# A change to a kernel

A Trainium2 kernel in Tile for eight cores. Each change is traced through the code before it is run; then its result is given, and at the end why.

## The inputs

From the reference program:

~~~python
kernel_name = 'mk_xattn_ffn_d1_seqx_r4_c04711'
~~~

The reference program's inputs, by name, type and shape, before any split over the cores:

~~~text
x: bfloat16 [4, 512, 256]
ctx_1024: bfloat16 [4, 512, 256]
L0_xattn_Wq: bfloat16 [256, 256]
L0_xattn_bq: bfloat16 [256]
L0_xattn_Wk: bfloat16 [256, 256]
L0_xattn_bk: bfloat16 [256]
L0_xattn_Wv: bfloat16 [256, 256]
L0_xattn_bv: bfloat16 [256]
L0_xattn_Wo: bfloat16 [256, 256]
L0_xattn_bo: bfloat16 [256]
L0_ffn_w1: bfloat16 [1024, 256]
L0_ffn_b1: bfloat16 [1024]
L0_ffn_w2: bfloat16 [256, 1024]
L0_ffn_b2: bfloat16 [256]
~~~

## The kernel

This version passes the check below.

~~~python
import numpy as np
import concourse.bass as bass
import concourse.tile as tile
from concourse import mybir
from concourse.libnrt import (
    PhysicalAddress,
    get_dma_mask_from_physical,
    logical_to_physical_core_id,
)
from concourse.kernels.custom_comms.operand import DstId, remote_transfer
BF = mybir.dt.bfloat16
FP16 = mybir.dt.float16
F32 = mybir.dt.float32
ALU = mybir.AluOpType
ACT = mybir.ActivationFunctionType
AX = mybir.AxisListType
ENG = mybir.EngineType
ALL8 = ("core_a", "core_b", "hbm")
L = 512
MAGIC = 1536.0
def input_shard_spec():
    batch = (("core_a", "core_b"), None, None)
    return {
        "x": batch,
        "ctx_1024": batch,
        "L0_xattn_Wq": ("hbm", None),
        "L0_xattn_bq": ("hbm",),
        "L0_xattn_Wk": ("hbm", None),
        "L0_xattn_bk": ("hbm",),
        "L0_xattn_Wv": ("hbm", None),
        "L0_xattn_bv": ("hbm",),
        "L0_ffn_w1": (ALL8, None),
        "L0_ffn_w2": (None, ALL8),
    }
def _tables():
    p = np.arange(128)
    m = np.arange(128)
    fwd = np.zeros((128, 2, 2, 2, 128))
    for tt in range(2):
        t = (2 * p + tt)[:, None]
        for par in range(2):
            ang = 2 * np.pi * (((2 * m + par)[None, :] * t) % L) / L
            fwd[:, tt, par, 0] = np.cos(ang)
            fwd[:, tt, par, 1] = np.sin(ang)
        fwd[:, tt, 0, 1, 0] = (-1.0) ** t[:, 0]
    fwd /= 16.0
    inv = np.zeros((128, 2, 3, 256))
    tau = np.arange(256)[None, :]
    for par in range(2):
        ang = 2 * np.pi * (((2 * m + par)[:, None] * tau) % L) / L
        inv[:, 0, par] = 2 * np.cos(ang)
        inv[:, 1, par] = 2 * np.sin(ang)
    inv[0, 0, 0] = 1.0
    inv[0, 1, 0] = (-1.0) ** tau[0]
    inv[:, :, 2] = -inv[:, :, 1]
    ident = np.eye(128)
    head = (p[:, None] // 16 == np.arange(8)[None, :]).astype(float)
    ind = np.zeros((128, 4, 32))
    ind[:, 0] = np.concatenate([head, head, head, head], 1)
    ind[:, 1] = np.concatenate([head, -head, head, -head], 1)
    ind[:, 2:4] = -ind[:, 0:2]
    dm = np.zeros((128, 16))
    for h in range(8):
        dm[h, h] = dm[8 + h, h] = 0.5
        dm[h, 8 + h] = 0.5
        dm[8 + h, 8 + h] = -0.5
    row = np.zeros((128, 128))
    row[0, 0] = L / 16.0
    f16 = np.float16
    sel = np.zeros((128, 128))
    for h in range(8):
        sel[h, h::8] = 1.0
    e0 = np.zeros((128, 128))
    e0[0] = 1.0
    cst = np.concatenate([ident, np.zeros((128, 128)), ind.reshape(128, 128), dm, row, sel, e0], 1).astype(f16)
    cst[:, 128:256] = (np.eye(128).astype(np.uint16) * 0x3F80).view(f16)
    return fwd.reshape(128, 1024).astype(f16), inv.reshape(128, 1536).astype(f16), cst
def kernel(tc, ins, outs):
    nc = tc.nc
    with (
        tc.sbuf_pool(name="sb", bufs=1) as sb,
        tc.psum_pool(name="psA", bufs=2) as psA,
        tc.psum_pool(name="psB", bufs=3) as psB,
        tc.psum_pool(name="psC", bufs=2) as psC,
        tc.psum_pool(name="psF", bufs=1) as psF,
        tc.manual_schedule(engines={ENG.PE, ENG.DVE, ENG.Activation, ENG.Pool}),
    ):
        _body(tc, nc, ins, outs, sb, psA, psB, psC, psF)
def _body(tc, nc, ins, outs, sb, psA, psB, psC, psF):
    out = outs[0]
    fwd_np, inv_np, cst_np = _tables()
    fwd_d = nc.inline_tensor(fwd_np, name="dft_fwd")
    inv_d = nc.inline_tensor(inv_np, name="dft_inv")
    cst_d = nc.inline_tensor(cst_np, name="consts")
    NC = cst_np.shape[1]
    x_d, ctx_d = ins["x"], ins["ctx_1024"]
    V, S, G, T = nc.vector, nc.scalar, nc.gpsimd, nc.tensor
    def row(ap):
        return ap.unsqueeze(0)
    def t(shape, dt, name):
        return sb.tile(shape, dt, name=name)
    def pa(shape, dt, name):
        return psA.tile(shape, dt, name=name, tag="A")
    def pb(shape, dt, name):
        return psB.tile(shape, dt, name=name, tag="B")
    def pcc(shape, dt, name):
        return psC.tile(shape, dt, name=name, tag="C")
    x_sb = t([128, 4, 256], BF, "x_sb")
    c_sb = t([128, 4, 256], BF, "c_sb")
    fwd = t([128, 2, 2, 2, 128], FP16, "fwd")
    inv = t([128, 2, 3, 256], FP16, "inv")
    cst = t([128, NC], FP16, "cst")
    wkq = t([128, 2, 256], BF, "wkq")
    wv = t([128, 256], BF, "wv")
    wo = t([128, 2, 256], BF, "wo")
    w12 = t([128, 2, 256], BF, "w12")
    bqk = t([128, 3, 128], BF, "bqk")
    b2 = t([128, 256], BF, "b2")
    bo = t([128, 256], BF, "bo")
    b1 = t([128, 1024], BF, "b1")
    xo = t([128, 2, 256], BF, "xo")
    def half(ap, h):
        return ap[0, h * 256 : (h + 1) * 256, :].rearrange("(p t) d -> p (t d)", t=2)
    def hv(tl, h):
        return tl[:, 2 * h : 2 * h + 2, :].rearrange("p t d -> p (t d)")
    dma = nc.sync.dma_start
    dma(hv(x_sb, 0), half(x_d, 0))
    dma(hv(x_sb, 1), half(x_d, 1))
    dma(
        c_sb[:].rearrange("p (h t) d -> p h (t d)", h=2),
        ctx_d[0, :, :].rearrange("(h p t) d -> p h (t d)", h=2, t=2),
    )
    dma(fwd[:].rearrange("p a b c d -> p (a b c d)"), fwd_d[:, :])
    dma(cst[:], cst_d[:, :])
    dma(w12[:, 0], ins["L0_ffn_w1"][:, :])
    dma(w12[:, 1].rearrange("p (t f) -> p t f", t=2), ins["L0_ffn_w2"][:, :].rearrange("(t p) f -> p t f", p=128))
    dma(wkq[:, 0], ins["L0_xattn_Wk"][:, :])
    dma(wkq[:, 1], ins["L0_xattn_Wq"][:, :])
    dma(wv[:], ins["L0_xattn_Wv"][:, :].rearrange("(h k) d -> k h d", k=16))
    dma(wo[:], ins["L0_xattn_Wo"][:, :].rearrange("(t p) c -> p t c", p=128))
    dma(bqk[:, 1, :], row(ins["L0_xattn_bk"][:]).broadcast_to([128, 128]))
    dma(bqk[:, 0, :], row(ins["L0_xattn_bq"][:]).broadcast_to([128, 128]))
    dma(bqk[:, 2, :], row(ins["L0_xattn_bv"][:]).broadcast_to([128, 128]))
    dma(inv[:].rearrange("p a b c -> p (a b c)"), inv_d[:, :])
    pid = nc.sync.partition_id()
    dma(xo[:], x_d[0, bass.ds((pid % 2) * 256, 256), :].rearrange("(t p) d -> p t d", p=128))
    dma(bo[:], row(ins["L0_xattn_bo"][:]).broadcast_to([128, 256]))
    dma(b2[:], row(ins["L0_ffn_b2"][:]).broadcast_to([128, 256]))
    dma(b1[:], row(ins["L0_ffn_b1"][:]).broadcast_to([128, 1024]))
    id16 = cst[:, 0:128]
    ident = cst[:, 128:256].bitcast(BF)
    ind = cst[:, 256:384].rearrange("p (a b) -> p a b", a=4)
    dmask = cst[0:16, 384:400]
    dc0 = cst[:, 400:528]
    sel = cst[0:16, 528:656]
    ones0 = cst[:, 656:784]
    zf = t([128, 512], BF, "zf")
    V.memset(zf[:], 0.0)
    eps = t([128, 1], F32, "eps")
    V.memset(eps[:], 1e-5)
    warm = t([128, 1], F32, "warm")
    S.preload_act_table_set("natural_log_exp_and_others")
    ones_f = t([128, 128], F32, "ones_f")
    G.memset(ones_f[:], 1.0 / (1024 * 256))
    mcol = t([128, 1], BF, "mcol")
    G.memset(mcol[:], -1.0 / 256)
    self_ = t([16, 128], F32, "self")
    mhalf = t([128, 1], F32, "mhalf")
    G.memset(mhalf[:], -0.5)
    pf = psF.tile([128, 512], F32, name="pf")
    def fill(n, cols=512):
        for _ in range(n):
            T.matmul(pf[:, 0:cols], lhsT=zf[:, 0:128], rhs=zf[:, 0:cols], start=True, stop=True)
    absall = t([128, 8, 2], F32, "absall")
    wall = t([128, 8, 512], BF, "wall")
    oall = t([128, 2, 256], FP16, "oall")
    yall = t([128, 2, 8, 256], BF, "yall")
    cm = tc.collective(
        replica_groups=[list(range(8))],
        shared_outs=[absall[:], wall[:], oall[:], yall[:]],
        sems=6,
    )
    cc = cm.__enter__()
    s_abs, s_w, s_pair, s_y0, s_ya, s_yb = cc.sems
    st = t([128, 4, 6], F32, "st")
    mv = t([128, 4, 2], F32, "mv")
    lnv = t([128, 4], F32, "lnv")
    rstd = t([128, 4], F32, "rstd")
    V.bn_stats(st[:, 0, :], x_sb[:, 0, :])
    V.bn_stats(st[:, 1, :], x_sb[:, 1, :])
    V.bn_aggr(mv[:, 0, :], st[:, 0, :])
    V.bn_aggr(mv[:, 1, :], st[:, 1, :])
    V.bn_stats(st[:, 2, :], x_sb[:, 2, :])
    V.bn_stats(st[:, 3, :], x_sb[:, 3, :])
    V.bn_aggr(mv[:, 2, :], st[:, 2, :])
    V.bn_aggr(mv[:, 3, :], st[:, 3, :])
    for hh in range(2):
        r = slice(2 * hh, 2 * hh + 2)
        S.activation(lnv[:, r], mv[:, r, 1], ACT.Ln, bias=eps[:])
        S.activation(rstd[:, r], lnv[:, r], ACT.Exp, scale=-0.5)
    ce = t([128, 2, 256], FP16, "ce")
    cd = t([128, 2, 256], FP16, "cd")
    G.tensor_tensor(ce[:], c_sb[:, 0:2, :], c_sb[:, 2:4, :], ALU.add)
    G.tensor_tensor(cd[:], c_sb[:, 0:2, :], c_sb[:, 2:4, :], ALU.subtract)
    xn = t([128, 4, 256], FP16, "xn")
    for i in range(4):
        V.tensor_scalar(xn[:, i, :], x_sb[:, i, :], mv[:, i, 0:1], rstd[:, i : i + 1], ALU.subtract, ALU.mult)
    xe = t([128, 2, 256], FP16, "xe")
    xd = t([128, 2, 256], FP16, "xd")
    V.tensor_tensor(xe[:], xn[:, 0:2, :], xn[:, 2:4, :], ALU.add)
    V.tensor_tensor(xd[:], xn[:, 0:2, :], xn[:, 2:4, :], ALU.subtract)
    part = t([128, 2], F32, "part")
    junk = t([128, 256], BF, "junk")
    S.activation(junk[:], w12[:, 0], ACT.Abs, accum_out=part[:, 0:1])
    S.activation(junk[:], w12[:, 1], ACT.Abs, accum_out=part[:, 1:2])
    inc = cc.remote_dma_broadcast_einops(absall[:], part[:], remote_sem=s_abs, repeat="R p f -> S p R f")
    def dft_part(pp, par, src):
        for dt_ in range(2):
            for tt in range(2):
                T.matmul(
                    pp[dt_][:, :, par, :],
                    lhsT=src[:, tt, dt_ * 128 : (dt_ + 1) * 128],
                    rhs=fwd[:, tt, par, :, :],
                    start=tt == 0,
                    stop=tt == 1,
                )
    wT = t([128, 3, 2, 128], BF, "wT")
    fill(10)
    cfp = [pb([128, 2, 2, 128], F32, f"cf_ps{d}") for d in range(2)]
    xfp = [pcc([128, 2, 2, 128], F32, f"xf_ps{d}") for d in range(2)]
    dft_part(cfp, 0, ce)
    ps = pa([128, 2, 2, 128], BF, "ps_wT")
    for k in range(2):
        for d in range(2):
            T.transpose(ps[:, k, d, :], wkq[:, k, d * 128 : (d + 1) * 128], ident)
    S.copy(wT[:, 0:2], ps[:])
    dft_part(cfp, 1, cd)
    dft_part(xfp, 0, xe)
    dft_part(xfp, 1, xd)
    psv = pa([128, 2, 128], BF, "ps_wv")
    for d in range(2):
        T.transpose(psv[:, d, :], wv[:, d * 128 : (d + 1) * 128], ident)
    cf = t([128, 2, 2, 2, 128], FP16, "cf")
    S.copy(cf[:, 0], cfp[0][:])
    V.tensor_copy(cf[:, 1], cfp[1][:])
    cc.wait_inc(s_abs, inc, acquire=[absall[:]])
    xf = t([128, 2, 2, 2, 128], FP16, "xf")
    S.copy(xf[:, 0], xfp[0][:])
    S.copy(wT[:, 2], psv[:])
    tot = t([128, 2], F32, "tot")
    V.tensor_reduce(tot[:], absall[:].rearrange("p r k -> p k r"), AX.X, ALU.add)
    V.tensor_copy(xf[:, 1], xfp[1][:])
    def proj(f, k, cs, p):
        for dt_ in range(2):
            T.matmul(
                p[:],
                lhsT=wT[:, k, dt_, :],
                rhs=f[:, dt_, cs],
                start=dt_ == 0,
                stop=dt_ == 1,
            )
            if dt_ == 0 and cs == 0:
                T.matmul(
                    p[:, 0, 0:1],
                    lhsT=bqk[:, 1 - k, :],
                    rhs=dc0[:, 0:1],
                    start=False,
                    stop=False,
                    skip_group_check=True,
                )
    wop = t([128, 2, 256], BF, "wop")
    for j in range(2):
        for ct in range(2):
            G.tensor_copy(
                wop[:, j, ct * 128 : (ct + 1) * 128].rearrange("p (k h) -> p k h", h=8),
                wo[:, j, ct * 128 : (ct + 1) * 128].rearrange("p (h k) -> p k h", k=16),
            )
    K = t([128, 2, 2, 128], FP16, "K")
    KX = t([128, 2, 128], FP16, "KX")
    kf = [pb([128, 2, 128], F32, f"kf{cs}") for cs in range(2)]
    proj(cf, 0, 1, kf[1])
    proj(cf, 0, 0, kf[0])
    S.copy(K[:, 1], kf[1][:])
    S.copy(K[:, 0], kf[0][:])
    pm = pa([128, 2], F32, "pm")
    T.matmul(pm[:], lhsT=ones_f[:], rhs=tot[:], start=True, stop=True)
    def flat(ap):
        return ap.rearrange("p a b -> p (a b)")
    G.tensor_copy(KX[:, 0, 0:1], K[:, 1, 0, 0:1])
    G.memset(K[:, 1, 0, 0:1], 0.0)
    G.tensor_copy(flat(KX[:])[:, 1:256], flat(K[:, 0])[:, 1:256])
    qf = [pcc([128, 2, 128], F32, f"qf{cs}") for cs in range(2)]
    proj(xf, 1, 0, qf[0])
    proj(xf, 1, 1, qf[1])
    mw = t([128, 4], F32, "mw")
    V.tensor_scalar(mw[:, 0:2], pm[:], 1e-5, None, ALU.max)
    thr = t([128, 4], F32, "thr")
    V.tensor_scalar(thr[:, 0:2], mw[:, 0:2], 0.5, None, ALU.mult)
    V.tensor_scalar(thr[:, 2:4], mw[:, 0:2], -0.5, None, ALU.mult)
    qs = t([128, 2, 2, 128], FP16, "qs")
    P1 = t([128, 2, 2, 128], FP16, "P1")
    P2 = t([128, 2, 2, 128], FP16, "P2")
    V.tensor_tensor(P1[:, 0], qf[0][:], K[:, 0], ALU.mult)
    S.copy(qs[:, 1], qf[1][:])
    S.copy(qs[:, 0], qf[0][:])
    V.tensor_tensor(P1[:, 1], qs[:, 1], K[:, 1], ALU.mult)
    V.tensor_tensor(P2[:, 1], qs[:, 1], KX[:], ALU.mult)
    V.tensor_tensor(P2[:, 0], qs[:, 0], K[:, 1], ALU.mult)
    vf = [pb([128, 2, 128], F32, f"vf{cs}") for cs in range(2)]
    for cs in range(2):
        for par in range(2):
            dc = cs == 0 and par == 0
            for dt_ in range(2):
                T.matmul(
                    vf[cs][:, par, :],
                    lhsT=cf[:, dt_, cs, par, :],
                    rhs=wT[:, 2, dt_, :],
                    start=dt_ == 0,
                    stop=dt_ == 1 and not dc,
                )
            if dc:
                T.matmul(
                    vf[cs][:, par, :],
                    lhsT=dc0,
                    rhs=bqk[:, 2, :].rearrange("p (h k) -> p k h", k=16),
                    start=False,
                    stop=True,
                )
    Vv = t([128, 2, 2, 128], FP16, "Vv")
    VX = t([128, 2, 128], FP16, "VX")
    S.copy(Vv[:, 0], vf[0][:])
    S.copy(Vv[:, 1], vf[1][:])
    xb = t([128, 2, 256], F32, "xb")
    G.tensor_tensor(xb[:], xo[:], bo[:].unsqueeze(1).broadcast_to([128, 2, 256]), ALU.add)
    xm = t([128, 2], F32, "xm")
    xc0 = t([128, 2, 256], FP16, "xc0")
    for i in range(2):
        S.activation(junk[:], xb[:, i], ACT.Copy, scale=-1.0 / 256, accum_out=xm[:, i : i + 1])
    for i in range(2):
        S.activation(xc0[:, i], xb[:, i], ACT.Identity, bias=xm[:, i : i + 1])
    G.tensor_copy(VX[:], Vv[:, 0])
    G.tensor_copy(VX[0:1, 0, :], Vv[0:1, 1, 0, :])
    G.memset(Vv[0:1, 1, 0, :], 0.0)
    pP = pa([128, 2, 2, 32], F32, "pP")
    for cs, P in ((0, P1), (1, P2)):
        for par in range(2):
            for j in range(2) if cs == 0 else (1, 0):
                T.matmul(
                    pP[:, cs, par, :],
                    lhsT=P[:, j, par, :],
                    rhs=ind[:, par + (2 if cs and j == 0 else 0), :],
                    start=j == cs,
                    stop=j == 1 - cs,
                )
    Psb = t([128, 2, 2, 32], FP16, "Psb")
    SC = 256.0 / (L * 16)
    gt = t([128, 2, 256], BF, "gt")
    lt = t([128, 2, 256], BF, "lt")
    qw = t([128, 2, 256], BF, "qw")
    def compare(k):
        V.tensor_scalar(lt[:, k], w12[:, k], thr[:, 2 + k : 3 + k], None, ALU.is_lt)
        V.tensor_scalar(gt[:, k], w12[:, k], thr[:, k : k + 1], None, ALU.is_gt)
    compare(0)
    fill(1)
    V.tensor_scalar(Psb[:], pP[:], SC, None, ALU.mult)
    compare(1)
    V.tensor_tensor(qw[:].rearrange("p a b -> p (a b)"), gt[:].rearrange("p a b -> p (a b)"), lt[:].rearrange("p a b -> p (a b)"), ALU.subtract)
    corr = pa([32, 256], F32, "corr")
    order = [(0, 0), (0, 1), (1, 0), (1, 1)]
    for n, (cs, par) in enumerate(order):
        T.matmul(corr[:], lhsT=Psb[:, cs, par, :], rhs=inv[:, cs, par, :], start=n == 0, stop=n == 3)
    pw = pa([128, 4, 128], BF, "pw12")
    for k in range(4):
        T.transpose(pw[:, k, :], qw[:, k // 2, (k % 2) * 128 : (k % 2) * 128 + 128], ident)
    qwT = t([128, 512], BF, "qwT")
    S.copy(qwT[:], pw[:].rearrange("p a b -> p (a b)"))
    inc = cc.remote_dma_broadcast_einops(wall[:], qwT[:], remote_sem=s_w, repeat="R p f -> S p R f")
    pwo = pcc([128, 2, 256], BF, "pwo")
    pwm = pcc([128, 2], F32, "pwm")
    for ct in range(2):
        for j in range(2):
            T.transpose(pwo[:, ct, j * 128 : (j + 1) * 128], wop[:, j, ct * 128 : (ct + 1) * 128], ident)
    for ct in range(2):
        for j in range(2):
            T.matmul(pwm[:, ct : ct + 1], lhsT=wop[:, j, ct * 128 : (ct + 1) * 128], rhs=mcol[:], start=j == 0, stop=j == 1)
    fill(3)
    V.tensor_copy(self_[:], sel)
    v16 = t([32, 16], F32, "v16")
    v8 = t([32, 8], F32, "v8")
    V.max(v16[:, 0:8], corr[:])
    swap = [(i ^ 8) for i in range(32)]
    V.stream_shuffle(v16[:, 8:16], v16[:, 0:8], swap)
    nb = t([32, 1], F32, "nb")
    V.tensor_reduce(nb[:], v16[:], AX.X, ALU.max, negate=True)
    V.max(v8[:], v16[:])
    Ex = t([16, 256], FP16, "Ex")
    S.activation(Ex[:], corr[0:16, :], ACT.Exp, bias=nb[0:16, :])
    E6 = t([16, 6], F32, "E6")
    ssum = t([16, 1], F32, "ssum")
    S.activation(E6[:], v8[0:16, 0:6], ACT.Exp, bias=nb[0:16, :], accum_out=ssum[:])
    W = t([16, 256], FP16, "W")
    V.scalar_tensor_tensor(W[:], corr[0:16, :], v8[0:16, 5:6], Ex[:], ALU.is_ge, ALU.mult)
    woT = t([128, 2, 256], BF, "woT")
    woC = t([128, 2, 256], FP16, "woC")
    wom = t([128, 2], F32, "wom")
    S.copy(wom[:], pwm[:])
    S.copy(woT[:], pwo[:])
    for ct in range(2):
        S.activation(woC[:, ct], pwo[:, ct], ACT.Identity, bias=wom[:, ct : ct + 1])
    pW = pa([128, 2, 16], F32, "pW")
    for tt in range(2):
        T.matmul(pW[:, tt, :], lhsT=W[:].rearrange("h (p t) -> h t p", t=2)[:, tt, :], rhs=dmask, start=True, stop=True)
    WT = t([128, 2, 16], FP16, "WT")
    V.tensor_copy(WT[:], pW[:])
    pF = pa([128, 2, 2, 8], F32, "pF")
    for cs in range(2):
        for par in range(2):
            for tt in range(2):
                T.matmul(
                    pF[:, cs, par, :],
                    lhsT=fwd[:, tt, par, cs, :],
                    rhs=WT[:, tt, par * 8 : par * 8 + 8],
                    start=tt == 0,
                    stop=tt == 1,
                )
    prs = pa([128, 1], F32, "prs")
    T.matmul(prs[:], lhsT=self_[:], rhs=ssum[:], start=True, stop=True)
    fill(2)
    Fs = t([128, 2, 2, 8], FP16, "Fs")
    V.tensor_copy(Fs[:], pF[:])
    PA = t([128, 2, 2, 128], FP16, "PA")
    PB = t([128, 2, 2, 128], FP16, "PB")
    RI = t([128, 2, 2, 128], FP16, "RI")
    def hk(ap):
        return ap.rearrange("p a (k h) -> p a k h", h=8)
    def bc(cs):
        return Fs[:, cs].unsqueeze(2).broadcast_to([128, 2, 16, 8])
    V.tensor_tensor(hk(PA[:, 0]), hk(Vv[:, 0]), bc(0), ALU.mult)
    V.tensor_tensor(hk(PB[:, 0]), hk(Vv[:, 1]), bc(1), ALU.mult)
    G.tensor_tensor(hk(PB[:, 1]), hk(VX[:]), bc(1), ALU.mult)
    V.tensor_tensor(hk(PA[:, 1]), hk(Vv[:, 1]), bc(0), ALU.mult)
    V.tensor_tensor(RI[:, 0], PA[:, 0], PB[:, 0], ALU.subtract)
    rc = t([128, 1], F32, "rc")
    V.reciprocal(rc[:], prs[:])
    V.tensor_tensor(RI[:, 1], PA[:, 1], PB[:, 1], ALU.add)
    osb = t([128, 2, 256], FP16, "osb")
    po = [pcc([128, 256], F32, f"po{hf}") for hf in range(2)]
    for cs in range(2):
        for hf in range(2):
            for par in range(2):
                T.matmul(
                    po[hf][:],
                    lhsT=RI[:, cs, par, :],
                    rhs=inv[:, cs, par + (hf if par else 0), :],
                    start=cs + par == 0,
                    stop=cs + par == 2,
                )
    S.activation(osb[:, 0], po[0][:], ACT.Copy, scale=rc[:])
    V.tensor_scalar(osb[:, 1], po[1][:], rc[:], None, ALU.mult)
    S.preload_act_table_set("gelu_and_others")
    for arm in tc.SwitchCoreId([ENG.Pool], n=128):
        me = arm.logical % 8
        node = arm.node_id_4 & 1
        transfers = []
        taken = 0
        for hf in (0, 1):
            pd = logical_to_physical_core_id(arm.logical - me % 2 + hf, node, trn_type="TRN2")
            to = PhysicalAddress.from_phys(pd)
            free = get_dma_mask_from_physical(arm.pa.phys, pd) & ~taken
            eng = [e for e in range(16) if free >> e & 1][:8]
            mask = sum(1 << e for e in eng)
            taken |= mask
            assert len(eng) == 8
            transfers.append(
                remote_transfer(
                    dst_ids=[DstId(rid=to.rid, pnc=to.pnc)],
                    dma_engine_mask=mask,
                    remote_sem=s_pair.sem,
                    src=osb[:, hf],
                    dst=oall[:, me % 2],
                )
            )
        cc.remote_dma_fused(transfers)
    cc.wait_inc(s_pair, 16, acquire=[oall[:]])
    cc.wait_inc(s_w, inc, acquire=[wall[:]])
    xc = [pcc([128, 256], F32, f"xc{i}") for i in range(2)]
    xs = [pb([128, 256], F32, f"xs{i}") for i in range(2)]
    xr = pb([128, 2, 256], F32, "xr")
    def head(p, i):
        T.matmul(p[:], lhsT=id16, rhs=xc0[:, i, :], start=True, stop=False)
    def heads(p, i):
        for s in range(2):
            T.matmul(p[:], lhsT=oall[:, s, i * 128 : (i + 1) * 128], rhs=woC[:, s, :], start=False, stop=s == 1)
    for i in range(2):
        head(xs[i], i)
        head(xc[i], i)
    fill(6)
    for i in range(2):
        heads(xs[i], i)
        heads(xc[i], i)
    for i in range(2):
        T.matmul(xr[:, i], lhsT=ones0, rhs=bo[:], start=True, stop=False)
        T.matmul(xr[:, i], lhsT=ones0, rhs=b2[:], start=False, stop=False)
        T.matmul(xr[:, i], lhsT=ident, rhs=xo[:, i, :], start=False, stop=False)
        for s in range(2):
            T.matmul(xr[:, i], lhsT=oall[:, s, i * 128 : (i + 1) * 128], rhs=woT[:, s, :], start=False, stop=s == 1)
    fill(2)
    xqT = t([128, 2, 2, 128], BF, "xqT")
    x1b = t([128, 2, 256], F32, "x1b")
    xsq = t([128, 256], BF, "xsq")
    mx = [t([128, 8], F32, f"mx_{i}") for i in range(2)]
    q16 = [t([128, 256], FP16, f"q16_{i}") for i in range(2)]
    xq = [t([128, 256], BF, f"xq_{i}") for i in range(2)]
    def var(i):
        S.activation(xsq[:], xs[i][:], ACT.Square, accum_out=mx[i][:, 1:2])
        G.tensor_scalar(mx[i][:, 2:3], mx[i][:, 1:2], (1.0 + 1e-5) / 256, 1e-10, ALU.mult, ALU.add)
        G.tensor_tensor(mx[i][:, 3:4], mx[i][:, 2:3], mhalf[:], ALU.pow)
    def amax(i):
        V.tensor_reduce(mx[i][:, 0:1], xc[i][:], AX.X, ALU.max, apply_absolute_value=True)
    def step(i):
        V.tensor_scalar(mx[i][:, 4:5], mx[i][:, 0:1], 1e-10, 1.0 / 127.0, ALU.max, ALU.mult)
    def inv_step(i):
        V.reciprocal(mx[i][:, 5:6], mx[i][:, 4:5])
    def quant(i):
        V.tensor_scalar(q16[i][:], xc[i][:], mx[i][:, 5:6], MAGIC, ALU.mult, ALU.add)
    def deq(i):
        V.scalar_tensor_tensor(mx[i][:, 6:7], mx[i][:, 4:5], mx[i][:, 3:4], mw[:, 0:1], ALU.mult, ALU.mult)
    def scaled(i):
        V.tensor_scalar(xq[i][:], q16[i][:], -MAGIC, mx[i][:, 6:7], ALU.add, ALU.mult)
    px = [pa([128, 2, 128], BF, f"px_{i}") for i in range(2)]
    def turn(i):
        for d in range(2):
            T.transpose(px[i][:, d, :], xq[i][:, d * 128 : (d + 1) * 128], ident)
        S.copy(xqT[:, i], px[i][:])
    var(0)
    var(1)
    amax(0)
    step(0)
    amax(1)
    inv_step(0)
    step(1)
    quant(0)
    inv_step(1)
    deq(0)
    scaled(0)
    quant(1)
    deq(1)
    scaled(1)
    S.copy(x1b[:].rearrange("p a b -> p (a b)"), xr[:].rearrange("p a b -> p (a b)"))
    ph = {}
    def bias1(i, n):
        ph[i, n] = pb([128, 512], F32, f"ph_{i}{n}")
        T.matmul(ph[i, n][:], lhsT=ones0, rhs=b1[:, n * 512 : (n + 1) * 512], start=True, stop=False)
    bias1(0, 0)
    bias1(0, 1)
    turn(0)
    h = t([128, 2, 1024], BF, "h")
    am = t([128, 2, 8], F32, "am")
    sq = t([128, 1024], BF, "sq")
    hq = t([128, 2, 1024], FP16, "hq")
    hT = t([128, 2, 8, 128], BF, "hT")
    y = t([128, 2, 256], BF, "y")
    pt = {}
    def ffn1(i, n):
        for d in range(2):
            T.matmul(
                ph[i, n][:],
                lhsT=xqT[:, i, d, :],
                rhs=wall[:, 4 * n : 4 * n + 4, d * 128 : (d + 1) * 128],
                start=False,
                stop=d == 1,
            )
        S.activation(h[:, i, n * 512 : (n + 1) * 512], ph[i, n][:], ACT.Gelu)
    FLOOR = 1e-5 * 1e-5**0.5
    def absmax(i, n):
        V.tensor_reduce(am[:, i, n : n + 1], h[:, i, n * 512 : (n + 1) * 512], AX.X, ALU.max, apply_absolute_value=True)
        if n == 0:
            V.tensor_scalar(am[:, i, 2:3], am[:, i, 0:1], FLOOR, None, ALU.max)
    def scale(i):
        V.tensor_scalar(am[:, i, 3:4], am[:, i, 1:2], am[:, i, 2:3], 1.0 / 127.0, ALU.max, ALU.mult)
        V.reciprocal(am[:, i, 4:5], am[:, i, 3:4])
        V.tensor_scalar(hq[:, i], h[:, i], am[:, i, 4:5], MAGIC, ALU.mult, ALU.add)
    def transposes(i):
        pt[i] = [pa([128, 3, 128], FP16, f"pt_{i}0"), pa([128, 5, 128], FP16, f"pt_{i}1")]
        for f in range(8):
            p = pt[i][0][:, f, :] if f < 3 else pt[i][1][:, f - 3, :]
            T.transpose(p, hq[:, i, f * 128 : (f + 1) * 128], id16)
    def ffn2(i):
        py = pcc([128, 256], F32, f"py_{i}")
        for f in range(8):
            T.matmul(py[:], lhsT=hT[:, i, f, :], rhs=wall[:, f, 256:512], start=f == 0, stop=f == 7)
        return py
    def rms_a(i):
        S.activation(sq[:], h[:, i], ACT.Square, accum_out=am[:, i, 5:6])
    def rms_b(i):
        G.tensor_scalar(am[:, i, 5:6], am[:, i, 5:6], 1.0 / 1024.0, 1e-5, ALU.mult, ALU.add)
        G.tensor_tensor(am[:, i, 6:7], am[:, i, 5:6], mhalf[:], ALU.pow)
        G.tensor_tensor(am[:, i, 6:7], am[:, i, 6:7], am[:, i, 3:4], ALU.mult)
        G.tensor_tensor(am[:, i, 7:8], am[:, i, 6:7], mw[:, 1:2], ALU.mult)
    ov = out[:, :, :].rearrange("b (s i p) d -> p i (b s) d", s=2, i=2)
    def gather(i, pieces):
        for arm in tc.SwitchCoreId([ENG.Pool, ENG.SP], n=256):
            me = arm.logical % 8
            node = arm.node_id_4 & 1
            phys = [logical_to_physical_core_id(arm.logical - me + r, node, trn_type="TRN2") for r in range(8)]
            to = PhysicalAddress.from_phys(phys[0])
            masks = [get_dma_mask_from_physical(q, phys[0]) for q in phys]
            if not me:
                nc.sync.dma_start(ov[:, i, 0], y[:, i])
            for r, sem in pieces:
                if me:
                    cc.remote_dma_fused(
                        [
                            remote_transfer(
                                dst_ids=[DstId(rid=to.rid, pnc=to.pnc)],
                                dma_engine_mask=masks[me],
                                remote_sem=sem.sem,
                                src=y[r, i],
                                dst=yall[r, i, me],
                            )
                        ]
                    )
                else:
                    cc.wait_inc(sem, sum(bin(m).count("1") for m in masks[1:]), acquire=[yall[r, i]])
                    nc.sync.dma_start(ov[r, i, 1:8], yall[r, i, 1:8])
    bias1(1, 0)
    ffn1(0, 0)
    turn(1)
    ffn1(0, 1)
    bias1(1, 1)
    rms_a(0)
    ffn1(1, 0)
    ffn1(1, 1)
    absmax(0, 0)
    absmax(0, 1)
    scale(0)
    transposes(0)
    rms_b(0)
    absmax(1, 0)
    S.activation(hT[:, 0, 0:3], pt[0][0][:], ACT.Copy, bias=-MAGIC)
    V.tensor_scalar(hT[:, 0, 3:8], pt[0][1][:], -MAGIC, None, ALU.add)
    rms_a(1)
    absmax(1, 1)
    scale(1)
    py0 = ffn2(0)
    transposes(1)
    S.activation(hT[:, 1, 0:3], pt[1][0][:], ACT.Copy, bias=-MAGIC)
    V.scalar_tensor_tensor(y[:, 0], py0[:], am[:, 0, 7:8], x1b[:, 0], ALU.mult, ALU.add)
    V.tensor_scalar(hT[:, 1, 3:8], pt[1][1][:], -MAGIC, None, ALU.add)
    rms_b(1)
    gather(0, [(slice(0, 128), s_y0)])
    py1 = ffn2(1)
    V.scalar_tensor_tensor(y[:, 1], py1[:], am[:, 1, 7:8], x1b[:, 1], ALU.mult, ALU.add)
    gather(1, [(slice(0, 64), s_ya), (slice(64, 128), s_yb)])
    cm.__exit__(None, None, None)
~~~

## The check

Each version is built for the chip and then run in the instruction-level simulator with its race detector on. The run must end, and the outputs must be finite and agree with the reference within bounds. A version can fail by a data race, a semaphore race, a deadlock, NaN or inf, wrong values, a read of memory that it has not written, or a refusal by the build. The simulator fills memory that was never written with NaN and refuses most reads of bytes that still belong to an earlier tile. Tile gives a tile its slot at its first write; tiles of one tag take their slots in the order in which the code first writes them, while other ready work may be reordered; a deadlock over slots is found when the kernel is built.

## Change 1, to the kernel above

~~~diff
--- before.py
+++ after.py
@@ -178,10 +178,10 @@
     cm = tc.collective(
         replica_groups=[list(range(8))],
         shared_outs=[absall[:], wall[:], oall[:], yall[:]],
-        sems=6,
+        sems=5,
     )
     cc = cm.__enter__()
-    s_abs, s_w, s_pair, s_y0, s_ya, s_yb = cc.sems
+    s_abs, s_w, s_pair, s_y0, s_y1 = cc.sems
     st = t([128, 4, 6], F32, "st")
     mv = t([128, 4, 2], F32, "mv")
     lnv = t([128, 4], F32, "lnv")
@@ -246,10 +246,10 @@
     cc.wait_inc(s_abs, inc, acquire=[absall[:]])
     xf = t([128, 2, 2, 2, 128], FP16, "xf")
     S.copy(xf[:, 0], xfp[0][:])
-    S.copy(wT[:, 2], psv[:])
     tot = t([128, 2], F32, "tot")
     V.tensor_reduce(tot[:], absall[:].rearrange("p r k -> p k r"), AX.X, ALU.add)
     V.tensor_copy(xf[:, 1], xfp[1][:])
+    V.tensor_copy(wT[:, 2], psv[:])
     def proj(f, k, cs, p):
         for dt_ in range(2):
             T.matmul(
@@ -334,10 +334,6 @@
     G.tensor_tensor(xb[:], xo[:], bo[:].unsqueeze(1).broadcast_to([128, 2, 256]), ALU.add)
     xm = t([128, 2], F32, "xm")
     xc0 = t([128, 2, 256], FP16, "xc0")
-    for i in range(2):
-        S.activation(junk[:], xb[:, i], ACT.Copy, scale=-1.0 / 256, accum_out=xm[:, i : i + 1])
-    for i in range(2):
-        S.activation(xc0[:, i], xb[:, i], ACT.Identity, bias=xm[:, i : i + 1])
     G.tensor_copy(VX[:], Vv[:, 0])
     G.tensor_copy(VX[0:1, 0, :], Vv[0:1, 1, 0, :])
     G.memset(Vv[0:1, 1, 0, :], 0.0)
@@ -383,7 +379,7 @@
     for ct in range(2):
         for j in range(2):
             T.matmul(pwm[:, ct : ct + 1], lhsT=wop[:, j, ct * 128 : (ct + 1) * 128], rhs=mcol[:], start=j == 0, stop=j == 1)
-    fill(3)
+    fill(5)
     V.tensor_copy(self_[:], sel)
     v16 = t([32, 16], F32, "v16")
     v8 = t([32, 8], F32, "v8")
@@ -407,6 +403,10 @@
     S.copy(woT[:], pwo[:])
     for ct in range(2):
         S.activation(woC[:, ct], pwo[:, ct], ACT.Identity, bias=wom[:, ct : ct + 1])
+    for i in range(2):
+        S.activation(junk[:], xb[:, i], ACT.Copy, scale=-1.0 / 256, accum_out=xm[:, i : i + 1])
+    for i in range(2):
+        S.activation(xc0[:, i], xb[:, i], ACT.Identity, bias=xm[:, i : i + 1])
     pW = pa([128, 2, 16], F32, "pW")
     for tt in range(2):
         T.matmul(pW[:, tt, :], lhsT=W[:].rearrange("h (p t) -> h t p", t=2)[:, tt, :], rhs=dmask, start=True, stop=True)
@@ -425,7 +425,7 @@
                 )
     prs = pa([128, 1], F32, "prs")
     T.matmul(prs[:], lhsT=self_[:], rhs=ssum[:], start=True, stop=True)
-    fill(2)
+    fill(4)
     Fs = t([128, 2, 2, 8], FP16, "Fs")
     V.tensor_copy(Fs[:], pF[:])
     PA = t([128, 2, 2, 128], FP16, "PA")
@@ -494,7 +494,7 @@
     for i in range(2):
         head(xs[i], i)
         head(xc[i], i)
-    fill(6)
+    fill(3)
     for i in range(2):
         heads(xs[i], i)
         heads(xc[i], i)
@@ -504,7 +504,6 @@
         T.matmul(xr[:, i], lhsT=ident, rhs=xo[:, i, :], start=False, stop=False)
         for s in range(2):
             T.matmul(xr[:, i], lhsT=oall[:, s, i * 128 : (i + 1) * 128], rhs=woT[:, s, :], start=False, stop=s == 1)
-    fill(2)
     xqT = t([128, 2, 2, 128], BF, "xqT")
     x1b = t([128, 2, 256], F32, "x1b")
     xsq = t([128, 256], BF, "xsq")
@@ -531,18 +530,21 @@
     def turn(i):
         for d in range(2):
             T.transpose(px[i][:, d, :], xq[i][:, d * 128 : (d + 1) * 128], ident)
-        S.copy(xqT[:, i], px[i][:])
+        if i == 0:
+            S.copy(xqT[:, i], px[i][:])
+        else:
+            V.tensor_copy(xqT[:, i], px[i][:])
     var(0)
     var(1)
     amax(0)
     step(0)
-    amax(1)
     inv_step(0)
-    step(1)
     quant(0)
-    inv_step(1)
     deq(0)
     scaled(0)
+    amax(1)
+    step(1)
+    inv_step(1)
     quant(1)
     deq(1)
     scaled(1)
@@ -595,8 +597,7 @@
     def rms_b(i):
         G.tensor_scalar(am[:, i, 5:6], am[:, i, 5:6], 1.0 / 1024.0, 1e-5, ALU.mult, ALU.add)
         G.tensor_tensor(am[:, i, 6:7], am[:, i, 5:6], mhalf[:], ALU.pow)
-        G.tensor_tensor(am[:, i, 6:7], am[:, i, 6:7], am[:, i, 3:4], ALU.mult)
-        G.tensor_tensor(am[:, i, 7:8], am[:, i, 6:7], mw[:, 1:2], ALU.mult)
+        G.tensor_scalar(am[:, i, 7:8], am[:, i, 6:7], am[:, i, 3:4], mw[:, 1:2], ALU.mult, ALU.mult)
     ov = out[:, :, :].rearrange("b (s i p) d -> p i (b s) d", s=2, i=2)
     def gather(i, pieces):
         for arm in tc.SwitchCoreId([ENG.Pool, ENG.SP], n=256):
@@ -625,25 +626,25 @@
                     nc.sync.dma_start(ov[r, i, 1:8], yall[r, i, 1:8])
     bias1(1, 0)
     ffn1(0, 0)
+    ffn1(0, 1)
     turn(1)
-    ffn1(0, 1)
     bias1(1, 1)
-    rms_a(0)
     ffn1(1, 0)
     ffn1(1, 1)
+    rms_a(0)
     absmax(0, 0)
     absmax(0, 1)
     scale(0)
+    rms_b(0)
     transposes(0)
-    rms_b(0)
     absmax(1, 0)
     S.activation(hT[:, 0, 0:3], pt[0][0][:], ACT.Copy, bias=-MAGIC)
-    V.tensor_scalar(hT[:, 0, 3:8], pt[0][1][:], -MAGIC, None, ALU.add)
-    rms_a(1)
+    S.activation(hT[:, 0, 3:8], pt[0][1][:], ACT.Copy, bias=-MAGIC)
     absmax(1, 1)
     scale(1)
     py0 = ffn2(0)
     transposes(1)
+    rms_a(1)
     S.activation(hT[:, 1, 0:3], pt[1][0][:], ACT.Copy, bias=-MAGIC)
     V.scalar_tensor_tensor(y[:, 0], py0[:], am[:, 0, 7:8], x1b[:, 0], ALU.mult, ALU.add)
     V.tensor_scalar(hT[:, 1, 3:8], pt[1][1][:], -MAGIC, None, ALU.add)
@@ -651,5 +652,5 @@
     gather(0, [(slice(0, 128), s_y0)])
     py1 = ffn2(1)
     V.scalar_tensor_tensor(y[:, 1], py1[:], am[:, 1, 7:8], x1b[:, 1], ALU.mult, ALU.add)
-    gather(1, [(slice(0, 64), s_ya), (slice(64, 128), s_yb)])
+    gather(1, [(slice(0, 128), s_y1)])
     cm.__exit__(None, None, None)
~~~

### Trace

1. The diff, hunk by hunk.
- `sems=5`: `s_ya, s_yb` become one `s_y1`.
- `wT[:, 2]` from `psv` (tag A) moves from `S.copy` to `V.tensor_copy`, after `xf[:, 1]`.
- The `xm`/`xc0` block (SBUF `junk`, `xb`, `xm`, `xc0`) moves on S to after `woC`.
- Fill counts change: 3→5, 2→4, 6→3, and one `fill(2)` goes. All write `pf` (tag of psF, one bank).
- `turn(1)` copies `px[1]` on V instead of S.
- `amax(1)`, `step(1)`, `inv_step(1)` move after `scaled(0)` on V.
- `rms_b` merges two G multiplies into one `tensor_scalar` with two [128,1] scalars.
- In the tail, `ffn1(0, 1)` precedes `turn(1)`, `rms_a(0)` and `rms_a(1)` move later, `rms_b(0)` moves before `transposes(0)`, and `hT[:, 0, 3:8]` moves from V to S.
- `gather(1, ...)` has one piece of 128 rows on `s_y1`.

2. Semaphores. `cc.sems` unpacks five names from `sems=5`. Does any line still name `s_ya` or `s_yb`? The only use was the last `gather`, now `[(slice(0, 128), s_y1)]`. A sender with `me`=1..7 runs one `remote_dma_fused` with `src=y[r, i]`, `dst=yall[r, i, me]`, on `masks[me]`. Core 0 waits on the sum of bit counts over `masks[1:]`, once. First sender `me`=1, middle 4 and last 7 each contribute the bits of their own mask, so the total matches exactly when all seven have landed. `s_y0` serves only i=0 and `s_y1` only i=1, so increments of one gather cannot meet the wait of the other. Rows 0..127 of `y[:, 1]` are all sent and all stored by `ov[r, i, 1:8]`; row group 0 goes through `ov[:, i, 0]`. Coverage is complete.

3. `wT[:, 2]` on V. `psv` is [128,2,128] BF, and the destination slice has the same shape and dtype; the Trainium skill's PSUM page allows VectorE to read PSUM of any dtype. Who reads `wT[:, 2]`? Only the `vf` matmuls, traced after `proj`, and `wT` is a tile whose accesses are tracked. Could the slot cycle? Tag A with two slots goes `ps`, `psv`, `pm`, `pP`, `corr`, `pw`, `pW`, `pF`, `prs`, `px_0`, `px_1`, then the four `pt`. `pm` can take the slot of `ps`, freed by `S.copy(wT[:, 0:2], ps[:])`. `pP` needs `psv` gone. V runs `tot`, `xf[:, 1]`, `wT[:, 2]`, and only then `mw`, which needs `pm`. Nothing that V does before `wT[:, 2]` waits for `pm` or `pP`. No cycle.

4. The moved `xm`/`xc0` block. `xb` is written by `G.tensor_tensor(xb[:], ...)` earlier. `xm` is written by accumulate before `bias=xm[:, i : i + 1]` reads it. Is `xc0` read before the new place? Its sole reader is `head`, in the loop after `cc.wait_inc(s_w, ...)`, later than the new writer. `junk` was last used for the `Abs` sums and is scratch. S at that point has finished `Ex`, `E6`, `wom`, `woT`, `woC`; the block precedes the gelu table preload, and Copy and Identity are filler functions in every set. The result is the same arithmetic.

5. Fill matmuls. Each writes `pf[:, 0:cols]` from `zf`, which `V.memset(zf[:], 0.0)` fills. Nothing reads `pf`. The counts alter time only.

6. V's reordered quantisation. For i=0: `amax`, `step`, `inv_step`, `quant`, `deq`, `scaled`. `deq(0)` reads `mx[0][:, 3:4]` from G, which needs column 2 and S's `var(0)`. S runs `var(0)`, `var(1)` before anything depending on V. For i=1 the order is `amax`, `step`, `inv_step`, `quant`, `deq`, `scaled`: column 0, then 4, then 5, then `q16`, then 6, each written before its read. `xc[1]` is held longer by V, so does `py_1` starve? `py_0` and `py_1` come long after `quant(1)` on V. The order closes.

7. Tag B in the tail. Slots go `xs0`, `xs1`, `xr`, then `ph_00`, `ph_01`, `ph_10`, `ph_11`. `ph_00` and `ph_01` need the two `var` reads; `ph_10` needs `x1b`'s copy on S, traced before the biases. `bias1(1, 1)` needs `ph_00` freed by the gelu of `ffn1(0, 0)`, which stands earlier on S. PE order is `bias1(1, 0)`, `ffn1(0, 0)`, `ffn1(0, 1)`, two transposes into `px_1`, `bias1(1, 1)`, `ffn1(1, 0)`. Of `xqT`, `ffn1(0, *)` needs only `xqT[:, 0]`, copied on S in `turn(0)`, before any gelu. `ffn1(1, *)` needs V's copy of `px[1]`, and V reaches it after `scaled(1)` with nothing else in front. No ring forms.

8. Tag A in the tail. `pt_00` and `pt_01` need `px_0` (S copy) and `px_1` (V copy) released. V's copy precedes `absmax(0, 0)`, hence `scale(0)`, hence `hq[:, 0]`. `transposes(1)` needs both S reads of `pt[0]`. On S those come after the four gelus and `rms_a(0)`, and before `rms_a(1)`; they wait only for `transposes(0)`. V meanwhile runs `absmax(1, 0)`, `absmax(1, 1)`, `scale(1)` from gelu outputs. PE runs `ffn2(0)`, fed by both S copies, then `transposes(1)`. S then does `rms_a(1)`, `hT[:, 1, 0:3]`; V does `y[:, 0]`, then `hT[:, 1, 3:8]`. All edges point forward in the text.

9. `hT[:, 0, 3:8]` on S: `ACT.Copy, bias=-MAGIC` on five FP16 blocks. The 0:3 part uses the identical form; the values are integers near 1536 within ±127, so the fp32 subtraction is exact and BF holds the integers. The transposed blocks are 128 wide with unit step, so every 2-byte pair fills an aligned word, as the PSUM page of the Trainium skill asks.

10. `rms_b`. The old pair was am6·am3, then ·mw1. The new `G.tensor_scalar(am7, am6, am3, mw1, mult, mult)` gives the same product in the same order. Both scalars are F32 [128,1] in SBUF, with no PSUM operand for Pool. Whether Pool takes two pointer scalars the Trainium skill does not say; the immediate form is already used on Pool. Are writers earlier? am5 comes from `rms_a(i)`: traced before `rms_b(0)` and before `rms_b(1)`. am3 comes from `scale(i)`, also earlier for both. `mw` is written far earlier. Consecutive Pool steps read only their own partitions, so each Q7 core reads what it wrote. `y[:, 0]` reads am7 after `rms_b(0)`; `y[:, 1]` after `rms_b(1)`.

11. Weighing. No fault was followed to a failure. The riskiest new access is the V read of `px[1]`, whose slot `pt` reuses; it closes because `V.tensor_copy(xqT[:, i], px[i][:])` stands before `scale(0)` on V. A residual doubt is Pool's two-pointer `tensor_scalar`. The forecast is that the version will pass.

Verdict before the run: it passes the check (chance of passing: 88 in 100).

### Result

The version passed the check.

## Why change 1 passed

A near version read memory that it had not written, or went out of bounds:

~~~text
concourse.bass_interp.WorkerFailure: Worker process crashed during simulation: 1 (exit code 1), 2 (exit code 1), 3 (exit code 1), 4 (exit code 1), 5 (exit code 1), 6 (exit code 1), 7 (exit code 1), 8 (exit code 1)
Worker 1 raised RuntimeError: Attempt to read data for sbuf tensor am_635 (id: 90) accessed memory that's uninitialized
(The other workers' errors are in this exception's `raised`, and on stderr.)
~~~

From that version to this one:

~~~diff
--- before.py
+++ after.py
@@ -598,6 +598,5 @@
         G.tensor_scalar(am[:, i, 5:6], am[:, i, 5:6], 1.0 / 1024.0, 1e-5, ALU.mult, ALU.add)
         G.tensor_tensor(am[:, i, 6:7], am[:, i, 5:6], mhalf[:], ALU.pow)
-        G.tensor_tensor(am[:, i, 6:7], am[:, i, 6:7], am[:, i, 3:4], ALU.mult)
-        G.tensor_tensor(am[:, i, 7:8], am[:, i, 6:7], mw[:, 1:2], ALU.mult)
+        G.tensor_scalar(am[:, i, 7:8], am[:, i, 6:7], am[:, i, 3:4], mw[:, 1:2], ALU.mult, ALU.mult)
     ov = out[:, :, :].rearrange("b (s i p) d -> p i (b s) d", s=2, i=2)
     def gather(i, pieces):
@@ -634,8 +633,8 @@
     ffn1(1, 1)
     rms_a(0)
-    rms_b(0)
     absmax(0, 0)
     absmax(0, 1)
     scale(0)
+    rms_b(0)
     transposes(0)
     absmax(1, 0)
~~~

The risk lies in `rms_b(0)`, which the change moves ahead of `transposes(0)`. It reads `am[:, i, 3:4]`, and only `scale(i)` writes that column, with `V.tensor_scalar(am[:, i, 3:4], ...)`. Here the order is `rms_a(0)`, `absmax(0, 0)`, `absmax(0, 1)`, `scale(0)`, `rms_b(0)`, so every column it reads has a writer traced before it: column 5 from `rms_a(0)`, column 3 from `scale(0)`.

The near version called `rms_b(0)` directly after `rms_a(0)`, two `absmax` calls and a `scale(0)` too early. Column 5 was already written, and column 6 comes from inside `rms_b`. At i=0 only `am[:, 0, 3:4]` had no earlier writer. The message names the tensor `am_635` and not the column; that the read was the multiply by `am[:, i, 3:4]` follows from the printed order, since every other read of `am` in that version has a writer traced before it.

The rule comes from the code and the message: dependencies follow traced order, so a read traced before its write receives no data edge from that write. Fusing the two multiplies does not bear on this, because both forms read column 3. The fused form, with two [128,1] scalars on Pool, built and ran.

The trace in hindsight. Step 10 decided it: "am3 comes from `scale(i)`, also earlier for both" is the condition that the near version broke. Step 11 ranked the V read of `px[1]` as riskiest, yet the near run failed on the column that step 10 had already closed. The result settles the doubt of steps 10 and 11 about Pool taking two pointer scalars, for the build and the simulator; behaviour on a chip is not run. No step rested on left-out lines.

To carry over. When a helper call that combines several columns of one scratch tile is moved earlier, list each column it reads and find the call that writes it before the new position; here `rms_b(0)` had to stay after `scale(0)`, not only after `rms_a(0)`.
